# A change to a kernel

A Trainium2 kernel in raw Bass. Each change is traced through the code before it is run; then its result is given, and at the end why.

## The inputs

From the reference program:

~~~python
kernel_name = 'mk_lm_tower_d1_tok_ids768_r4_fb9ed2'
~~~

The reference program's inputs, by name, type and shape:

~~~text
x: int32 [32, 128]
mask_BS_i1_0: int32 [32, 128]
fside_BSS_graph: float32 [32, 128, 128]
L0_tok_tok_emb: float32 [30522, 192]
L0_tok_seg_emb: float32 [2, 192]
L0_tok_pos_emb: float32 [128, 192]
L0_tok_dense_w: float32 [192, 192]
L0_tok_dense_b: float32 [192]
L0_tok_ln_gamma: float32 [192]
L0_tok_ln_beta: float32 [192]
L0_attn_Wq: float32 [192, 768]
L0_attn_bq: float32 [768]
L0_attn_Wk: float32 [192, 768]
L0_attn_bk: float32 [768]
L0_attn_Wv: float32 [192, 768]
L0_attn_bv: float32 [768]
L0_attn_Wo: float32 [768, 192]
L0_attn_bo: float32 [192]
L0_ffn_Wr: float32 [8, 192]
L0_ffn_Wi: float32 [8, 768, 192]
L0_ffn_bi: float32 [8, 768]
L0_ffn_Wo: float32 [8, 192, 768]
L0_ffn_bo: float32 [8, 192]
~~~

## The kernel

This version passes the check below. Parts that the changes do not touch are left out, as marked.

~~~python
import concourse.bass as bass
from concourse import mybir
from contextlib import ExitStack
f32 = mybir.dt.float32
f32r = mybir.dt.float32r
bf16 = mybir.dt.bfloat16
i32 = mybir.dt.int32
u32 = mybir.dt.uint32
ALU = mybir.AluOpType
ACT = mybir.ActivationFunctionType
AX = mybir.AxisListType
P = 128
B, S, D = 32, 128, 192
DC = D // 2
NH, HD = 12, 64
A = NH * HD
HALF = 32
BAND = 2 * HALF + 1
G = 4
NG = B // G
SLOT = HALF + S
PITCH = NH * SLOT
HEAD_PAIRS = ((0, 4), (4, 6))
NE, F = 8, 768
FC = F // P
T = B * S
REGION = T + P
ROW = D + 2
NOWHERE = NE * REGION
TILES = (2 * T + NE * (P - 1)) // P
NO_TOKEN = 2 * T
STEPS = T // P
EARLY, CONSTANTS = 6, 24
KC = 5
TERMS = ((0, 0), (1, 1), (2, 2), (0, 3), (3, 4))
def wait_apart(eng, passed, sem, value):
    if not isinstance(value, int):
        value = eng.to_reg(value)
        eng.wait_ge(passed, 1)
    if not isinstance(value, int) or value > 0:
        eng.wait_ge(sem, value)
def exists(m):
    return not isinstance(m, int) or 0 <= m < B
def wait_count(eng, sem, value):
    if not isinstance(value, int) or value > 0:
        eng.wait_ge(sem, value)
def attention_block(nc, dram, shared):
    route, ident, tile_row, step, filler, row_of, expert_of, end_of = shared
    x_ids, mask, graphT = dram["ids"], dram["mask"], dram["graphT"]
    out, shear, rows = dram["out"], dram["shear"], dram["rows"]
    ctx = ExitStack()
    with ctx:
        def sb(name, shape, dt=f32):
            return ctx.enter_context(nc.sbuf_tensor(name, shape, dt))
        def sem(name):
            return ctx.enter_context(nc.semaphore(name))
# ... lines 57 to 66 left out
        before = sb("before", [P, P], bf16)
# ... lines 68 to 107 left out
        prob = [sb(f"prob{k}", [P, NH, S]) for k in range(4)]
        zeros = prob[3][:].rearrange("p (o h) s -> p o (h s)", o=2)[:, 0, :]
        bias_row = {m: s_[:].rearrange("p (o h) s -> p o (h s)", o=2)[:, o, :]
                    for m, s_, o in (("q", score[0], 0), ("k", score[0], 1), ("v", score[1], 0))}
# ... lines 112 to 154 left out
        offset = sb("offset", [P, TILES])
        row_f = sb("row_f", [P, TILES])
        ps_s = ctx.enter_context(nc.psum_tensor("ps_s", [P, 1024], f32))
        ps_probT = [ctx.enter_context(nc.psum_tensor(f"ps_probT{i}", [P, 512], f32)) for i in range(2)]
        ps_o = ctx.enter_context(nc.psum_tensor("ps_o", [P, 1024], f32))
        ps_a = ctx.enter_context(nc.psum_tensor("ps_a", [P, 512], f32))
        ps_x = ctx.enter_context(nc.psum_tensor("ps_x", [P, 512], f32))
        ps_score = ps_s[:].rearrange("p (o i s) -> p o i s", o=2, s=S)
        ps_qk = [ps_s[:, 0:512], ps_s[:, 512:1024]]
        ps_oT = ps_o[:, 0:A].rearrange("p (c s) -> p c s", s=S)
        ps_attn = ps_o[:, A:A + D]
        ps_logits = ps_x[:, 0:NE]
        ps_rank = ps_x[:, 16:16 + NE]
        ps_total = ps_x[:, 32:32 + NE]
        ps_agg = ps_a[0:DC, 0:2 * S].rearrange("p (c s) -> p c s", s=S)
        ps_x2T = ps_agg
        ps_proj = ps_a[:, 2 * S:2 * S + D]
        ps_v = [ps_a, ps_x]
        emb_in = sem("emb_in")
        dense_in = sem("dense_in")
        const_in = sem("const_in")
        ids_in = sem("ids_in")
        w_in = {m: sem(f"w{m}_in") for m in "qkv"}
        pad_zero = sem("pad_zero")
        setup_pool = sem("setup_pool")
        setup_dve = sem("setup_dve")
        later = sem("later")
        plan = sem("plan")
        raw_in = sem("raw_in")
        raw_hi_done = sem("raw_hi_done")
        raw_lo_done = sem("raw_lo_done")
        split_out = sem("split_out")
        w_hi = sem("w_hi")
        w_lo = sem("w_lo")
        wv_lo = sem("wv_lo")
        graph_in = [sem(f"graph_in{k}") for k in range(G)]
        tok_in = [sem(f"tok_in{k}") for k in range(G)]
        staged = sem("staged")
        seg_done = sem("seg_done")
        emb_done = sem("emb_done")
        agg_mm = sem("agg_mm")
        agg_ev = sem("agg_ev")
        proj_mm = sem("proj_mm")
        h0_done = sem("h0_done")
        h0_rstd = sem("h0_rstd")
        hn_done = sem("hn_done")
        h1_done = sem("h1_done")
        kept = sem("kept")
        h1_stat = sem("h1_stat")
        h1_rstd = sem("h1_rstd")
        x_done = sem("x_done")
        x_lo = sem("x_lo")
        xt_mm = sem("xt_mm")
        xt_ev = sem("xt_ev")
        qk_mm = [sem("qk_mm_even"), sem("qk_mm_odd")]
        qk_ev = [sem("qk_ev_even"), sem("qk_ev_odd")]
        v_mm = [sem("v_mm_low"), sem("v_mm_high")]
# ... lines 212 to 244 left out
        def bcast(row):
            return bass.AP(row.tensor, row.offset, [[0, P]] + list(row.ap))
        def all_heads(stat, w=BAND):
            return stat[:].unsqueeze(2).broadcast_to([P, NH, w])
        def low_part_of(m, raw, eng, done):
            i = "qkv".index(m)
            flat = raw[:].rearrange("p a b -> p (a b)")
            before_this = 3 if m == "k" else 0
            eng.wait_ge(w_hi, 3 * i + 3)
            eng.tensor_tensor(w_split[m][:, 3, :], flat[:, 0:A], w_split[m][:, 0, :].bitcast(f32),
# ... lines 255 to 261 left out
        def _(sp):
# ... lines 263 to 266 left out
            sp.dma_start(seg_diff[:], bcast(dram["seg_emb"][1])).then_inc(emb_in, 16)
            def load_graph(n, k):
                sp.dma_start(graph[k][:], graphT[n]).then_inc(graph_in[k], 16)
            load_graph(0, 0)
            sp.dma_start(w_dense[0:DC], dram["dense_w"].rearrange("(c p) e -> p c e", p=DC)).then_inc(dense_in, 16)
            sp.dma_start(w_dense[DC:DC + 1, 1, :], dram["dense_b"].rearrange("(o n) -> o n", o=1)).then_inc(dense_in, 16)
            load_graph(1, 1)
            sp.dma_start(gamma[:], bcast(dram["ln_gamma"])).then_inc(const_in, 16)
            sp.dma_start(beta[:], bcast(dram["ln_beta"])).then_inc(const_in, 16)
            sp.dma_start(attn_bo[:], bcast(dram["attn_bo"])).then_inc(const_in, 16)
            load_graph(2, 2)
            load_graph(3, 3)
            for m, raw in (("q", qT), ("k", kT), ("v", v)):
                w, flat = dram["w" + m], raw[:].rearrange("p a b -> p (a b)")
                sp.dma_start(flat[:, 0:A], w[0:P]).then_inc(w_in[m], 16)
                sp.dma_start(flat[0:64, A:2 * A], w[P:D]).then_inc(w_in[m], 16)
                sp.dma_start(flat[64:P, A:2 * A], w[0:64]).then_inc(w_in[m], 16)
                sp.dma_start(flat[:, 2 * A:3 * A], w[64:D]).then_inc(w_in[m], 16)
                for p in (64, 96):
                    sp.dma_start(bias_row[m][p:p + 1, :], dram["b" + m].rearrange("(o n) -> o n", o=1)).then_inc(w_in[m], 16)
            sp.dma_start(w_router[:], dram["router"].rearrange("(c p) e -> p c e", p=DC)).then_inc(const_in, 16)
            sp.dma_start(w_o[:], dram["wo"].rearrange("(c p) e -> p c e", p=P)).then_inc(const_in, 16)
            sp.wait_ge(setup_pool, CONSTANTS)
            sp.dma_start(shear[0:P * PITCH].rearrange("(n h m) -> n h m", h=NH, m=SLOT)[:, :, 0:HALF],
                         prob[0][:, :, 0:HALF]).then_inc(pad_zero, 16)
            sp.dma_start(shear[P * PITCH:P * PITCH + HALF].rearrange("(o m) -> o m", o=1),
                         prob[0][0:1, 0, 0:HALF]).then_inc(pad_zero, 16)
            sp.dma_start(dram["w_up"][:, 4, 64:P, :].rearrange("e p f -> p e f"),
                         zeros[0:64].unsqueeze(1).broadcast_to([64, NE, F])).then_inc(pad_zero, 16)
            sp.wait_ge(pad_zero, 48)
            def store_h2(m, k):
                wait_apart(sp, setup_pool, h2_done, 3 * m + 1)
                sp.dma_start(out[bass.ds(m * S, S), :], h2[k % 2][:]).then_inc(out_free[k % 2], 16)
            def shift(c, k):
                wait_apart(sp, setup_pool, score_ev, 2 * c + 2)
                sp.dma_start(shear[0:P * PITCH].rearrange("(n h m) -> n h m", h=NH, m=SLOT)[:, :, HALF:SLOT],
                             score[k % 2][:]).then_inc(shear_out, 16)
                wait_apart(sp, setup_pool, shear_out, 16 * c + 16)
                wait_apart(sp, setup_pool, probT_mm, 3 * c - 9)
                sp.dma_start(prob[k][:, :, 0:BAND],
                             bass.AP(shear.tensor, 0, [[PITCH + 1, P], [SLOT, NH], [1, BAND]])).then_inc(band_in, 16)
            def load_raw(e, c):
                value = 176 * e + 64 * c
                if not isinstance(value, int) or value > 0:
                    wait_apart(sp, setup_pool, split_out, value)
                sp.dma_start(up_raw[0:DC], dram["wi"][bass.ds(e, 1), c * DC:(c + 1) * DC, :].rearrange("o p f -> (o p) f")
                             ).then_inc(raw_in, 16)
                if c:
                    sp.dma_start(up_raw[DC:DC + 1], dram["bi"][bass.ds(e, 1), :]).then_inc(raw_in, 16)
            def store_split(e, c):
                wait_apart(sp, setup_pool, raw_lo_done, 2 * e + c + 1)
                hi, lo = up_hi, up_raw
                if c == 0:
                    parts = ((hi, 0, 96, 0, 0), (hi, 0, 64, 1, 64), (hi, 64, 96, 2, 0), (lo, 0, 96, 3, 0))
                else:
                    parts = ((hi, 0, 32, 0, 96), (hi, 32, 96, 1, 0), (hi, 0, 96, 2, 32), (lo, 0, 32, 3, 96),
                             (lo, 32, 96, 4, 0), (hi, 96, 97, 4, 64), (lo, 96, 97, 4, 96))
                for src, r0, r1, chunk, at in parts:
                    sp.dma_start(dram["w_up"][bass.ds(e, 1), chunk, at:at + r1 - r0, :].rearrange("o p f -> (o p) f"),
                                 src[r0:r1].bitcast(f32)).then_inc(split_out, 16)
            def group(g):
                n = 4 * g
                if exists(n):
                    load_raw(g, 0)
                if exists(n + 4):
                    for k in range(G):
                        wait_apart(sp, setup_pool, agg_mm, n + k + 1)
                        load_graph(n + 4 + k, k)
                for k in range(G):
                    c = n + k
                    if exists(c - 4):
                        store_h2(c - 4, k)
                    if exists(c - 1):
                        wait_apart(sp, setup_pool, band_in, 16 * c)
                    if exists(c):
                        shift(c, k)
                    if exists(n) and k == 2:
                        store_split(g, 0)
                        load_raw(g, 1)
                    if exists(n) and k == 3:
                        store_split(g, 1)
            group(0)
            group(1)
            with sp.Fori(2, NG - 1) as g:
                group(g)
            group(NG - 1)
            group(NG)
            group(NG + 1)
            sp.wait_ge(split_out, 176 * NE)
            for k in range(2):
                sp.wait_ge(out_free[k], 16 * (B // 2 + 1))
        @block.gpsimd
        def _(pool):
            setup = [0]
            def made(ins):
                setup[0] += 1
                ins.then_inc(setup_pool, 1)
                pool.wait_ge(setup_pool, setup[0])
            made(pool.memset(ids[:, B:B + G], 0))
            pool.wait_ge(ids_in, 32)
            pool.tensor_copy(ids4[:], ids[:, 0:G]).then_inc(staged, 1)
            pool.wait_ge(staged, 1)
            def gather(k):
                pool.indirect_dma_start(tok[k][:], None, dram["tok_emb"],
                                        bass.IndirectOffsetOnAxis(ap=ids4[:, k:k + 1], axis=0)).then_inc(tok_in[k], 16)
            for k in range(G):
                gather(k)
            made(pool.memset(seg_i[:, B:B + G], 0))
            made(pool.tensor_copy(seg_f[:], seg_i[:]))
# ... lines 376 to 394 left out
            def rstd0(a):
                rstd(h0_done, 3 * a + 3, h_mv, h_ve, h_rstd, 1e-12, h0_rstd, a)
# ... lines 397 to 401 left out
            def keep(a, k):
                wait_apart(pool, setup_pool, h1_done, 2 * a + 2)
                pool.tensor_tensor(h_res[:, bass.ds(a, 1), :].rearrange("p o d -> p (o d)"), h1[k % 2][:],
                                   attn_bo[:], ALU.add).then_inc(kept, 1)
            def rstd1_(a):
                rstd(h1_stat, 2 * a + 2, mv1, ve1, rstd1, 1e-5, h1_rstd, a)
            def low_part(a, k):
                wait_apart(pool, setup_pool, x_done, 3 * a + 3)
                flat = x_cat[k % 2][:].rearrange("p c s -> p (c s)")
                pool.tensor_tensor(flat[:, D:2 * D], x_full[:], flat[:, 0:D], ALU.subtract).then_inc(x_lo, 1)
            def stage_seg(g):
                wait_apart(pool, setup_pool, seg_done, 4 * g + 4)
                pool.tensor_copy(seg4[:], seg_f[:, bass.ds(4 * g + 4, G)]).then_inc(staged, 1)
                wait_apart(pool, setup_pool, staged, 2 * g + 4)
            def stage_ids(g):
                pool.tensor_copy(ids4[:], ids[:, bass.ds(4 * g + 8, G)]).then_inc(staged, 1)
                wait_apart(pool, setup_pool, staged, 2 * g + 5)
            def subtract_max(n, k):
                wait_apart(pool, setup_pool, max_done, 2 * n + 2)
                band = prob[k][:, :, 0:BAND]
                pool.tensor_tensor(band, band, all_heads(band_max0[k % 2]), ALU.subtract).then_inc(sub_done, 1)
# ... lines 423 to 426 left out
            def rstd2_(n):
                rstd(h2_done, 3 * n + 3, mv2, ve2, rstd2, 1e-5, h2_rstd, n)
            def scatter(n, k):
                wait_apart(pool, setup_pool, placed, 9 * n + 9)
                pool.tensor_copy(row_a[k % 2][:, D + 1:D + 2], token_no[:, bass.ds(n, 1)]).then_inc(row_done, 1)
                wait_apart(pool, setup_pool, rowb_x, n + 1)
                pool.tensor_copy(row_b[k % 2][:, D + 1:D + 2], token_no[:, bass.ds(n, 1)]).then_inc(row_done, 1)
                wait_apart(pool, setup_pool, row_done, 2 * n + 2)
                for row, free, c in ((row_a, rowa_free, 0), (row_b, rowb_free, 1)):
                    pool.indirect_dma_start(rows, bass.IndirectOffsetOnAxis(ap=pos[k % 2][:, c:c + 1], axis=0),
                                            row[k % 2][:], None).then_inc(free[k % 2], 16)
            pool.wait_ge(staged, 2)
# ... lines 439 to 456 left out
            made(pool.memset(prob[0][:, :, 0:HALF], 0.0))
            made(pool.memset(zeros, 0.0))
            assert setup[0] == CONSTANTS
            for k in range(G + 2):
# ... lines 461 to 493 left out
            def group(g):
                n = 4 * g
                a = n + 4
                more = exists(a)
                if more:
                    stage_seg(g)
                for k in range(G):
                    c = n + k
                    first = (0, 1, 3, 3)[k]
                    if exists(c - 1):
                        subtract_max(c - 1, (k + 3) % G)
                    if more and k == 0:
                        embed(a, 0)
                    if more and k:
                        low_part(a + (0, 0, 1, 3)[k], (0, 0, 1, 3)[k])
                    if more and k == 2:
                        affine(a + 2, 2)
                    if exists(c - 5):
                        scatter(c - 5, (k + 3) % G)
                    if more and k < 2:
                        embed(a + k + 1, k + 1)
                        rstd0(a + k)
                        affine(a + k, k)
                    if more and k == 2:
                        rstd1_(a + 2)
                        rstd0(a + 3)
                    if exists(c - 3):
                        rstd2_(c - 3)
                    if more and k == 0:
                        rstd1_(a)
                        keep(a, 0)
                    if more and k == 1:
                        rstd0(a + 2)
                        rstd1_(a + 1)
                        keep(a + 1, 1)
                        embed(a + 3, 3)
                    if more and k == 2:
                        affine(a + 3, 3)
                        keep(a + 2, 2)
                        low_part(a + 2, 2)
                        rstd1_(a + 3)
                        keep(a + 3, 3)
                    if more and k == 3:
                        stage_ids(g)
                        for j in range(G):
                            gather(j)
                    if exists(n) and k in (1, 3):
                        low_raw(g, k // 2)
# ... lines 542 to 554 left out
        def _(act):
            def segment(a, k):
                wait_count(act, emb_done, 2 * a - 3)
                act.activation(seg_part[k % 2][:], seg_diff[:], ACT.Copy, scale=seg4[:, k:k + 1]).then_inc(seg_done, 1)
            def agg(a):
                act.wait_ge(agg_mm, a + 1)
                if not isinstance(a, int) or a:
                    act.wait_ge(proj_mm, a)
                act.activation(aggT[0:DC], ps_agg, ACT.Copy).then_inc(agg_ev, 1)
# ... lines 564 to 574 left out
            def qk(g, t):
                act.wait_ge(qk_mm[0], 6 * g + t + 1)
                j = 2 * t
                dst = (qT if j < 6 else kT)[:, j % 6, :]
                act.activation(dst, ps_qk[0], ACT.Copy).then_inc(qk_ev[0], 1)
            def v_low(n, k):
                act.wait_ge(v_mm[0], n + 1)
                act.activation(v[:, k, 0:A // 2], ps_v[0][:, 0:A // 2], ACT.Copy).then_inc(v_ev[0], 1)
# ... lines 583 to 596 left out
            def prob_t(n, k, u):
                act.wait_ge(probT_mm, 3 * n + u + 1)
                act.activation(probT[:, 4 * u:4 * u + 4, :], ps_probT[(3 * k + u) % 2][:].rearrange("p (h s) -> p h s", s=S),
                               ACT.Copy).then_inc(probT2_ev, 1)
            def fill(n, k):
                act.wait_ge(norm_done, 5 * n + 4)
                act.activation(prob[k][:, :, BAND:S], all_heads(p_zero, S - BAND), ACT.Copy).then_inc(fill_done, 1)
            def high_raw(e, c):
                act.wait_ge(raw_in, 48 * e + (16, 48)[c])
                act.activation(up_hi[0:DC + c], up_raw[0:DC + c], ACT.Copy).then_inc(raw_hi_done, 1)
# ... lines 607 to 614 left out
            def x2_t(n):
                act.wait_ge(x2T_mm, n + 1)
                act.activation(x2T[:], ps_x2T, ACT.Copy).then_inc(x2T_ev, 1)
            def exp_gap(n):
                act.wait_ge(choice, 8 * n + 8)
                act.activation(e_gap[:], gap[:], ACT.Exp).then_inc(e_gap_done, 1)
# ... lines 621 to 630 left out
            agg(2)
            x_t(0, 0)
            high("v", v)
            agg(3)
            x_t(1, 1)
            x_t(2, 2)
            x_t(3, 3)
            for t in range(6):
                qk(0, t)
            def group(g):
                n = 4 * g
                a = n + 4
                more = exists(a)
                for k in range(G):
                    c = n + k
                    first = (0, 1, 3, 3)[k]
                    k1, k2, k3 = (k + 3) % G, (k + 2) % G, (k + 1) % G
                    if more and k == 0:
                        act.wait_ge(staged, 2 * g + 4)
                        segment(a, 0)
                    if more and k < 3:
                        segment(a + k + 1, k + 1)
                    if exists(c):
                        scores(c, k, (0,))
                    if exists(c - 3):
                        prob_t(c - 3, k3, 1)
                    if exists(c):
                        v_low(c, k)
                    if exists(c - 4):
                        x2_t(c - 4)
                    if exists(c):
                        scores(c, k, (1,))
                    if more and k < 3:
                        agg(a + first)
                    if exists(c - 1):
                        exps(c - 1, k1)
                    if exists(c - 3):
                        prob_t(c - 3, k3, 2)
                        o_t(c - 3, 0)
                    if more and k == 3:
                        x_t(a + 2, 2)
                    if exists(c - 3):
                        o_t(c - 3, 1)
                    if more and k:
                        x_t(a + (0, 0, 1, 3)[k], (0, 0, 1, 3)[k])
                    if more and k == 1:
                        agg(a + 2)
                    if more and k == 3:
                        qk(g + 1, 0)
                    if exists(c - 2):
                        fill(c - 2, k2)
                    if exists(c - 4):
                        copy_row(c - 4, k)
                        exp_gap(c - 4)
                    if more and k == 3:
                        for t in range(1, 6):
                            qk(g + 1, t)
                    if exists(n) and k in (0, 2):
                        high_raw(g, k // 2)
            group(0)
            group(1)
            with act.Fori(2, NG - 1) as g:
                group(g)
            group(NG - 1)
            group(NG)
            group(NG + 1)
        @block.vector
        def _(dve):
            def residual(a, k):
                dve.wait_ge(proj_mm, a + 1)
                wait_count(dve, hn_done, a)
                dve.tensor_tensor(h0[:], ps_proj, emb[k % 2][:], ALU.add).then_inc(h0_done, 1)
                dve.wait_ge(h0_done, 3 * a + 1)
                dve.bn_stats(h_stats[:], h0[:]).then_inc(h0_done, 1)
                wait_apart(dve, setup_pool, h0_done, 3 * a + 2)
                dve.bn_aggr(h_mv[:], h_stats[:]).then_inc(h0_done, 1)
            def norm0(a):
                dve.wait_ge(h0_rstd, 2 * a + 2)
                dve.tensor_scalar(hn[:], h0[:], h_mv[:, 0:1], h_rstd[:, 0:1], ALU.subtract, ALU.mult).then_inc(hn_done, 1)
            def stat1(a, k):
                dve.wait_ge(h1_done, 2 * a + 2)
                dve.bn_stats(stats1[:], h1[k % 2][:]).then_inc(h1_stat, 1)
                wait_apart(dve, setup_pool, h1_stat, 2 * a + 1)
                dve.bn_aggr(mv1[:], stats1[:]).then_inc(h1_stat, 1)
            def x_parts(a, k):
                dve.wait_ge(h1_rstd, 2 * a + 2)
                if k >= 2 or not isinstance(a, int):
                    dve.wait_ge(xt_mm, a - 1)
                cat = x_cat[k % 2][:].rearrange("p c s -> p (c s)")
# ... lines 720 to 725 left out
            def qk(g, t):
                dve.wait_ge(qk_mm[1], 6 * g + t + 1)
                j = 2 * t + 1
                dst = (qT if j < 6 else kT)[:, j % 6, :]
                dve.tensor_copy(dst, ps_qk[1]).then_inc(qk_ev[1], 1)
            def v_high(n, k):
                dve.wait_ge(v_mm[1], n + 1)
                dve.tensor_copy(v[:, k, A // 2:A], ps_v[1][:, 0:A // 2]).then_inc(v_ev[1], 1)
# ... lines 734 to 752 left out
            def prob_t(n, k):
                dve.wait_ge(probT_mm, 3 * n + 1)
                dve.tensor_copy(probT[:, 0:4, :], ps_probT[(3 * k) % 2][:].rearrange("p (h s) -> p h s", s=S)).then_inc(probT_ev, 1)
            def residual2(n, k):
                dve.wait_ge(attn_mm, n + 1)
                dve.wait_ge(kept, n + 1)
                dve.wait_ge(out_free[k % 2], 8 * (n - k) + 16 * (k // 2) + 16)
                dve.tensor_tensor(h2[k % 2][:], ps_attn, h_res[:, bass.ds(n, 1), :].rearrange("p o d -> p (o d)"),
                                  ALU.add).then_inc(h2_done, 1)
                dve.wait_ge(h2_done, 3 * n + 1)
# ... lines 763 to 826 left out
            def group(g):
                n = 4 * g
                a = n + 4
                more = exists(a)
                for k in range(G):
                    c = n + k
                    first = (0, 1, 3, 3)[k]
                    k1, k2, k3 = (k + 3) % G, (k + 2) % G, (k + 1) % G
                    if exists(c - 3):
                        prob_t(c - 3, k3)
                    if exists(c - 1):
                        maximum(c - 1, k1)
                    if exists(c - 5):
                        place(c - 5, k1)
                    if exists(c - 4):
                        norm2(c - 4, k)
                    if more and k == 2:
                        norm0(a + 2)
                    if exists(c):
                        v_high(c, k)
                    if more and k:
                        x_parts(a + (0, 0, 1, 3)[k], (0, 0, 1, 3)[k])
                    if exists(c - 2):
                        normalise(c - 2, k2)
                    if more and k == 2:
                        stat1(a + 2, 2)
                    if more and k < 3:
                        residual(a + first, first)
                    if exists(c - 4):
                        choose(c - 4)
                    if more and k == 3:
                        qk(g + 1, 0)
                    if more and k < 3:
                        norm0(a + first)
                    if exists(c - 3):
                        residual2(c - 3, k3)
                    if more and k == 3:
                        qk(g + 1, 1)
                    if more and k == 2:
                        x_parts(a + 2, 2)
                    if more and k == 1:
                        residual(a + 2, 2)
                    if more and k < 3:
                        stat1(a + first, first)
                    if more and k == 3:
                        for t in range(2, 6):
                            qk(g + 1, t)
# ... lines 874 to 885 left out
            def per_expert(t_):
                return t_[:].unsqueeze(1).broadcast_to([P, TILES, NE])
            dve.wait_ge(later, 8)
            dve.wait_ge(rank_free, B + 1)
            step_of(dve.tensor_copy(end_of[:], route[:]))
            step_of(dve.tensor_tensor(count[:], route[:], base[:], ALU.subtract))
            step_of(dve.tensor_tensor(over[:], count[:].unsqueeze(2).broadcast_to([P, NE, STEPS]),
                                      step[:].unsqueeze(1).broadcast_to([P, NE, STEPS]), ALU.is_gt))
            step_of(dve.tensor_reduce(tiles[:], over[:], AX.X, ALU.add))
            step_of(dve.tensor_copy(upto[0][:], tiles[:]))
# ... lines 896 to 899 left out
            step_of(dve.tensor_scalar(jump[:], tiles[:], float(-P), float(REGION), ALU.mult, ALU.add))
            step_of(dve.tensor_tensor(passed, tile_no[:].unsqueeze(2).broadcast_to([P, TILES, NE]),
                                      per_expert(upto[3]), ALU.is_ge))
            step_of(dve.tensor_reduce(owner[:], passed, AX.X, ALU.add))
            step_of(dve.tensor_scalar(expert_of[:], owner[:], float(NE - 1), None, ALU.min))
            step_of(dve.tensor_tensor(jumps, passed, per_expert(jump), ALU.mult))
            step_of(dve.tensor_reduce(offset[:], jumps, AX.X, ALU.add))
# ... lines 907 to 909 left out
        def _(pe):
# ... lines 911 to 926 left out
            def turn_x(a, k, c=None):
                pe.wait_ge(x_lo, a + 1)
                wait_count(pe, xt_ev, a)
                if c is not None:
                    pe.wait_ge(v_ev[1], c + 1)
                    if exists(c - 4):
                        pe.wait_ge(choice, 8 * c - 31)
                for c in range(4):
                    mm = pe.transpose(ps_x[:, c * S:(c + 1) * S], x_cat[k % 2][:, c, :], ident[:])
                mm.then_inc(xt_mm, 1)
            def qk(g, j):
                bank, t = j % 2, j // 2
                if t == 0:
                    pe.wait_ge(xt_ev, 4 * g + 4)
                if t:
                    pe.wait_ge(qk_ev[bank], 6 * g + t)
                elif not isinstance(g, int) or g:
                    pe.wait_ge(score_ev, 8 * g)
                m = "q" if j < 6 else "k"
                for i, (cx, cw) in enumerate(TERMS):
                    mm = pe.matmul(ps_qk[bank], w_split[m][:, cw, (j % 6) * P:(j % 6 + 1) * P], xT[:, cx, :],
                                   start=i == 0, stop=i == KC - 1)
                mm.then_inc(qk_mm[bank], 1)
# ... lines 950 to 965 left out
            def scores(g, k, u):
                n = 4 * g + k
                if k == 0 and u == 0:
                    pe.wait_ge(qk_ev[0], 6 * g + 6)
                    pe.wait_ge(qk_ev[1], 6 * g + 6)
                else:
                    pe.wait_ge(score_ev, 2 * n + u)
                i0, i1 = HEAD_PAIRS[u]
# ... lines 974 to 978 left out
            def turn_prob(n, k, u):
                i = 3 * k + u
                if u == 2:
                    pe.wait_ge(probT_ev, n + 1)
                else:
                    wait_count(pe, probT2_ev, 2 * n - 1 + u)
                if u == 0:
# ... lines 986 to 989 left out
                mm.then_inc(probT_mm, 1)
            def weigh(n, k, u):
                if u == 0:
                    pe.wait_ge(probT_ev, n + 1)
                else:
                    pe.wait_ge(probT2_ev, 2 * n + u)
                if u == 0:
                    pe.wait_ge(v_ev[0], n + 1)
                    pe.wait_ge(v_ev[1], n + 1)
                if u == 2:
                    wait_count(pe, h2_done, 3 * n - 2)
                for h in range(4 * u, 4 * u + 4):
                    r = 64 * (h % 2)
                    mm = pe.matmul(ps_oT[r:r + 64, h // 2, :], v[:, k, h * HD:(h + 1) * HD], probT[:, h, :],
                                   start=True, stop=True)
                if u:
                    mm.then_inc(oT_mm, 1)
# ... lines 1007 to 1047 left out
            def group(g):
                n = 4 * g
                a = n + 4
                more = exists(a)
                for k in range(G):
                    c = n + k
                    first = (0, 1, 3, 3)[k]
                    k3 = (k + 1) % G
                    mixed = [a + j for j in (0, 1, 3, 4)] if more else [B] * 4
                    turned = [a + j for j in (0, 0, 1, 2)] if more else [B] * 4
                    if exists(c - 3):
                        turn_prob(c - 3, k3, 0)
                        turn_prob(c - 3, k3, 1)
                    if exists(c):
                        scores(g, k, 0)
                    if exists(c - 5):
                        rank(c - 5)
                    if exists(c):
                        values_low(c, k, mixed[k])
                    if exists(c - 3):
                        weigh(c - 3, k3, 0)
                    if exists(c):
                        values_high(c, k, turned[k])
                    if exists(c - 4):
                        turn_x2(c - 4, k, mixed[k])
                    if exists(c):
                        scores(g, k, 1)
                    if more and k < 3:
                        mix(a + first, first, c)
                    if exists(c - 3):
                        turn_prob(c - 3, k3, 2)
                    if exists(c - 4):
                        router(c - 4, turned[k])
                    if exists(c - 3):
                        weigh(c - 3, k3, 1)
                    if more and k < 3:
                        project(a + first)
                    if more and k == 3:
                        turn_x(a + 2, 2, c)
                    if exists(c - 3):
                        weigh(c - 3, k3, 2)
                    if more and k:
                        turn_x(a + (0, 0, 1, 3)[k], (0, 0, 1, 3)[k], c)
                    if more and k == 3:
                        qk(g + 1, 0)
                        qk(g + 1, 1)
                    if exists(c - 3):
                        output(c - 3)
                    if more and k == 1:
                        mix(a + 2, 2, c)
                        project(a + 2)
                    if more and k == 3:
                        for j in range(2, 12):
                            qk(g + 1, j)
# ... lines 1102 to 1108 left out
def expert_block(nc, dram, shared):
    route, ident, tile_row, step, filler, row_of, expert_of, end_of = shared
    out, rows = dram["out"], dram["rows"]
    ctx = ExitStack()
    with ctx:
        def sb(name, shape, dt=f32):
            return ctx.enter_context(nc.sbuf_tensor("ffn_" + name, shape, dt))
        def sem(name):
            return ctx.enter_context(nc.semaphore("ffn_" + name))
# ... lines 1118 to 1120 left out
        RING = 4
# ... lines 1122 to 1129 left out
        ps_xT = ctx.enter_context(nc.psum_tensor("ps_xT", [P, 512], f32))
        ps_h = [ctx.enter_context(nc.psum_tensor(f"ps_h{k}", [P, 1024], f32)) for k in range(2)]
        ps_hT = ctx.enter_context(nc.psum_tensor("ps_hT", [P, 1024], f32))
        ps_y = ctx.enter_context(nc.psum_tensor("ps_y", [P, 512], f32))
# ... lines 1134 to 1152 left out
        def load_expert(eng, e):
            eng.dma_start(w_in[:, e].bitcast(f32), dram["w_up"][e].rearrange("c p f -> p c f")).then_inc(w_in_sem[e], 16)
            eng.dma_start(w_out[:, e], dram["wout"][e].rearrange("(c p) n -> p c n", p=P)).then_inc(w_in_sem[e], 16)
        def fill_rows(eng, experts):
            for e in experts:
                at = eng.value_load(end_of[0:1, e:e + 1], min_val=0, max_val=NE * REGION - P)
                eng.dma_start(rows[bass.ds(at, P), :], filler[:]).then_inc(filled, 16)
        @block.sync
        def _(sp):
            sp.sem_inc(started, 1)
            load_expert(sp, 0)
            sp.dma_start(out_b[:], bass.AP(dram["bo"].tensor, 0, [[0, P], [D, NE], [1, D]])).then_inc(b_ready, 16)
            fill_rows(sp, range(0, NE, 2))
            sp.dma_start(rows[NOWHERE:NOWHERE + P, :], filler[:]).then_inc(filled, 16)
            sp.wait_ge(filled, 16 * (NE + 1))
            def load(t, k):
                at = sp.value_load(row_of[0:1, bass.ds(t, 1)], min_val=0, max_val=NOWHERE)
                sp.dma_start(x[k][:], rows[bass.ds(at, P), :]).then_inc(x_in[k], 16)
            for k in range(RING):
                load(k, k)
            for e in range(2, NE):
                load_expert(sp, e)
            with sp.Fori(0, TILES // RING - 1) as r:
                for k in range(RING):
                    t = RING * r + k
                    wait_apart(sp, started, y_done, 3 * t + 3)
                    load(t + RING, k)
            for t in range(TILES // RING * RING, TILES):
                sp.wait_ge(y_done, 3 * (t - RING) + 3)
                load(t, t % RING)
        @block.gpsimd
        def _(pool):
            for e in range(NE):
                pool.wait_ge(w_in_sem[e], 32)
                pool.sem_inc(w_ready, 1)
            def add(t, k):
                wait_apart(pool, started, y_done, 3 * t + 3)
                pool.indirect_dma_start(out, bass.IndirectOffsetOnAxis(ap=token[k][:], axis=0), yw[k][:], None,
                                        bounds_check=T - 1, oob_is_err=False, compute_op=ALU.add).then_inc(added, 16)
                wait_apart(pool, started, added, 16 * t + 16)
            with pool.Fori(0, TILES // 2) as r:
                for k in range(2):
                    add(2 * r + k, k)
            add(TILES - 1, (TILES - 1) % 2)
        @block.scalar
        def _(act):
            load_expert(act, 1)
            fill_rows(act, range(1, NE, 2))
            def split(t, k, kx):
                act.wait_ge(x_in[kx], 16 * (t // RING) + 16 if isinstance(t, int) else 4 * (t - kx) + 16)
                wait_count(act, xT_mm, t - 1)
                cat = x_cat[k][:].rearrange("p c s -> p (c s)")
                act.activation(cat[:, 0:D].bitcast(f32r), x[kx][:, 0:D], ACT.Copy).then_inc(x_hi, 1)
                act.activation(cat[:, 2 * D:2 * D + 64].bitcast(f32r), x[kx][:, P:D], ACT.Copy).then_inc(x_hi, 1)
            def x_t(t, k):
                act.wait_ge(xT_mm, t + 1)
                act.activation(xT[k][:], ps_xT[:].rearrange("p (c s) -> p c s", s=P), ACT.Copy).then_inc(xT_ev, 1)
            def gelu(t, k):
                act.wait_ge(h_mm, t + 1)
                act.activation(h[k][:], ps_h[k][:, 0:F], ACT.Gelu).then_inc(gelu_done, 1)
            act.wait_ge(made_d, 4)
            split(0, 0, 0)
            split(1, 1, 1)
            x_t(0, 0)
            x_t(1, 1)
            split(2, 0, 2)
            gelu(0, 0)
            def turn(t, k, kx):
                gelu(t, k)
                x_t(t + 1, 1 - k)
                split(t + 2, k, kx)
            with act.Fori(0, (TILES - 3) // 4) as r:
                for k in range(4):
                    turn(4 * r + 1 + k, (k + 1) % 2, (k + 3) % 4)
            for t in range((TILES - 3) // 4 * 4 + 1, TILES - 2):
                turn(t, t % 2, (t + 2) % 4)
            gelu(TILES - 2, (TILES - 2) % 2)
            x_t(TILES - 1, (TILES - 1) % 2)
            gelu(TILES - 1, (TILES - 1) % 2)
        @block.vector
        def _(dve):
            for k in range(2):
                dve.memset(x_cat[k][:, 3, 64:P], 0.0).then_inc(made_d, 1)
                dve.wait_ge(made_d, 2 * k + 1)
                dve.memset(x_cat[k][:, 3, 64:P:32], 1.0).then_inc(made_d, 1)
            def low(t, k, kx):
                dve.wait_ge(x_hi, 2 * t + 2)
                cat = x_cat[k][:].rearrange("p c s -> p (c s)")
                dve.tensor_tensor(cat[:, D:2 * D], x[kx][:, 0:D], cat[:, 0:D], ALU.subtract).then_inc(x_lo, 1)
            def h_t(t):
                for half in range(2):
                    dve.wait_ge(hT_mm, 2 * t + half + 1)
                    c0, c1 = ((0, 4), (4, 6))[half]
                    dve.tensor_copy(hT[:, c0:c1, :], ps_hT[:, c0 * P:c1 * P].rearrange("p (c s) -> p c s", s=P)).then_inc(hT_ev, 1)
            def finish(t, k, kx):
                e = dve.value_load(expert_of[0:1, bass.ds(t, 1)], min_val=0, max_val=NE - 1)
                dve.wait_ge(y_mm, t + 1)
                dve.tensor_tensor(y[k][:], ps_y[:, k * 256:k * 256 + D],
                                  out_b[:, bass.ds(e, 1), :].rearrange("p o n -> p (o n)"), ALU.add).then_inc(y_done, 1)
                dve.wait_ge(y_done, 3 * t + 1)
                if not isinstance(t, int) or t >= 2:
                    dve.wait_ge(added, 16 * t - 16)
                dve.tensor_scalar(yw[k][:], y[k][:], x[kx][:, D:D + 1], None, ALU.mult).then_inc(y_done, 1)
                dve.tensor_copy(token[k][:], x[kx][:, D + 1:D + 2]).then_inc(y_done, 1)
            low(0, 0, 0)
            low(1, 1, 1)
            dve.wait_ge(b_ready, 16)
            for t in range(4):
                h_t(t)
                low(t + 2, t % 2, (t + 2) % 4)
                finish(t, t % 2, t % 4)
            with dve.Fori(1, (TILES - 2) // 4) as r:
                for k in range(4):
                    t = 4 * r + k
                    h_t(t)
                    low(t + 2, k % 2, (k + 2) % 4)
                    finish(t, k % 2, k)
            for t in range((TILES - 2) // 4 * 4, TILES):
                h_t(t)
                if t + 2 < TILES:
                    low(t + 2, t % 2, (t + 2) % 4)
                finish(t, t % 2, t % 4)
        @block.tensor
        def _(pe):
            def turn_x(t, k):
                pe.wait_ge(x_lo, t + 1)
                wait_count(pe, xT_ev, t)
                for c in range(4):
                    mm = pe.transpose(ps_xT[:, c * P:(c + 1) * P], x_cat[k][:, c, :], ident[:])
                mm.then_inc(xT_mm, 1)
            def up(t, k):
                e = pe.value_load(expert_of[0:1, bass.ds(t, 1)], min_val=0, max_val=NE - 1)
                pe.wait_ge(w_ready, e + 1)
                pe.wait_ge(xT_ev, t + 1)
                for c0, c1 in ((0, 512), (512, F)):
                    for i, (cx, cw) in enumerate(TERMS):
                        mm = pe.matmul(ps_h[k][:, c0:c1], xT[k][:, cx, :],
                                       w_in[:, bass.ds(e, 1), cw, c0:c1].rearrange("p o f -> p (o f)"),
                                       start=i == 0, stop=i == KC - 1)
                mm.then_inc(h_mm, 1)
            def turn_h(t, k):
                for half, (c0, c1) in enumerate(((0, 4), (4, 6))):
                    if half == 0:
                        pe.wait_ge(gelu_done, t + 1)
                    for c in range(c0, c1):
                        mm = pe.transpose(ps_hT[:, c * P:(c + 1) * P], h[k][:, c * P:(c + 1) * P], ident[:])
                    mm.then_inc(hT_mm, 1)
            def down(t, k):
                e = pe.value_load(expert_of[0:1, bass.ds(t, 1)], min_val=0, max_val=NE - 1)
                for c in range(FC):
                    if c in (0, 4):
                        pe.wait_ge(hT_ev, 2 * t + (1 if c == 0 else 2))
                    mm = pe.matmul(ps_y[:, k * 256:k * 256 + D], hT[:, c, :],
                                   w_out[:, bass.ds(e, 1), c, :].rearrange("p o n -> p (o n)"),
                                   start=c == 0, stop=c == FC - 1)
                mm.then_inc(y_mm, 1)
            turn_x(0, 0)
            turn_x(1, 1)
            up(0, 0)
            def turn(t, k):
                turn_h(t - 1, k)
                up(t, (k + 1) % 2)
                turn_x(t + 1, k)
                down(t - 1, k)
            for t in (1, 2, 3, 4):
                turn(t, (t - 1) % 2)
            with pe.Fori(0, (TILES - 3 - 4) // 4) as r:
                for k in range(4):
                    turn(4 * r + 5 + k, k % 2)
            for t in range(5 + (TILES - 3 - 4) // 4 * 4, TILES - 1):
                turn(t, (t - 1) % 2)
            turn_h(TILES - 2, (TILES - 2) % 2)
            up(TILES - 1, (TILES - 1) % 2)
            down(TILES - 2, (TILES - 2) % 2)
            turn_h(TILES - 1, (TILES - 1) % 2)
            down(TILES - 1, (TILES - 1) % 2)
def tower(nc, dram):
    with ExitStack() as ctx:
        def sb(name, shape, dt=f32):
            return ctx.enter_context(nc.sbuf_tensor(name, shape, dt))
        shared = [sb("route", [P, NE]), sb("ident", [P, P]), sb("tile_row", [P, TILES]), sb("step", [P, STEPS]),
                  sb("filler", [P, ROW]), sb("row_of", [P, TILES], i32), sb("expert_of", [P, TILES], i32),
                  sb("end_of", [P, NE], i32)]
        attention_block(nc, dram, shared)
        expert_block(nc, dram, shared)
def kernel(x, mask_BS_i1_0, fside_BSS_graph, L0_tok_tok_emb, L0_tok_seg_emb, L0_tok_pos_emb, L0_tok_dense_w,
           L0_tok_dense_b, L0_tok_ln_gamma, L0_tok_ln_beta, L0_attn_Wq, L0_attn_bq, L0_attn_Wk, L0_attn_bk,
           L0_attn_Wv, L0_attn_bv, L0_attn_Wo, L0_attn_bo, L0_ffn_Wr, L0_ffn_Wi, L0_ffn_bi, L0_ffn_Wo, L0_ffn_bo):
    import numpy as np
    import concourse.bacc as bacc
    from concourse import mybir as mb
    from concourse.bass_utils import run_bass_kernel_spmd
    def turned(a, *axes):
        return np.ascontiguousarray(np.transpose(np.asarray(a), axes))
    def as_is(a):
        return np.ascontiguousarray(np.asarray(a))
    arrays = {
        "ids": turned(x, 1, 0), "mask": turned(mask_BS_i1_0, 1, 0), "graphT": turned(fside_BSS_graph, 0, 2, 1),
        "tok_emb": as_is(L0_tok_tok_emb), "seg_emb": as_is(L0_tok_seg_emb), "pos_emb": as_is(L0_tok_pos_emb),
        "dense_w": as_is(L0_tok_dense_w), "dense_b": as_is(L0_tok_dense_b), "ln_gamma": as_is(L0_tok_ln_gamma),
        "ln_beta": as_is(L0_tok_ln_beta), "wq": as_is(L0_attn_Wq), "bq": as_is(L0_attn_bq), "wk": as_is(L0_attn_Wk),
        "bk": as_is(L0_attn_bk), "wv": as_is(L0_attn_Wv), "bv": as_is(L0_attn_bv), "wo": as_is(L0_attn_Wo),
        "attn_bo": as_is(L0_attn_bo), "router": turned(L0_ffn_Wr, 1, 0), "wi": turned(L0_ffn_Wi, 0, 2, 1),
        "bi": as_is(L0_ffn_bi), "wout": turned(L0_ffn_Wo, 0, 2, 1), "bo": as_is(L0_ffn_bo),
    }
    nc = bacc.Bacc("TRN2", target_bir_lowering=False, num_devices=1)
    dram = {n: nc.dram_tensor(f"in_{n}", a.shape, mb.dt.from_np(a.dtype), kind="ExternalInput").ap()
            for n, a in arrays.items()}
    dram["out"] = nc.dram_tensor("out_rows", (T, D), f32, kind="ExternalOutput").ap()
    dram["shear"] = nc.dram_tensor("shear", (P * PITCH + HALF,), f32, kind="Internal").ap()
    dram["w_up"] = nc.dram_tensor("w_up", (NE, KC, P, F), f32, kind="Internal").ap()
    dram["rows"] = nc.dram_tensor("rows", (NOWHERE + P, ROW), f32, kind="Internal").ap()
    tower(nc, dram)
    r = run_bass_kernel_spmd(nc, [{f"in_{n}": a for n, a in arrays.items()}], core_ids=[0])
    return r.results[0]["out_rows"].reshape(B, S, D)
~~~

## The check

Each version is built for the chip and then run in the instruction-level simulator with its race detector on. The run must end, and the outputs must be finite and agree with the reference within bounds. A version can fail by a data race, a semaphore race, a deadlock, NaN or inf, wrong values, a read of memory that it has not written, or a refusal by the build. The simulator fills memory that was never written with NaN and refuses most reads of bytes that still belong to an earlier tile.

## Change 1, to the kernel above

~~~diff
--- before.py
+++ after.py
@@ -180,6 +180,7 @@
         setup_dve = sem("setup_dve")
         later = sem("later")
         plan = sem("plan")
+        zeros_out = sem("zeros_out")
         raw_in = sem("raw_in")
         raw_hi_done = sem("raw_hi_done")
         raw_lo_done = sem("raw_lo_done")
@@ -292,8 +293,8 @@
             sp.dma_start(shear[P * PITCH:P * PITCH + HALF].rearrange("(o m) -> o m", o=1),
                          prob[0][0:1, 0, 0:HALF]).then_inc(pad_zero, 16)
             sp.dma_start(dram["w_up"][:, 4, 64:P, :].rearrange("e p f -> p e f"),
-                         zeros[0:64].unsqueeze(1).broadcast_to([64, NE, F])).then_inc(pad_zero, 16)
-            sp.wait_ge(pad_zero, 48)
+                         zeros[0:64].unsqueeze(1).broadcast_to([64, NE, F])).then_inc(zeros_out, 16)
+            sp.wait_ge(pad_zero, 32)
             def store_h2(m, k):
                 wait_apart(sp, setup_pool, h2_done, 3 * m + 1)
                 sp.dma_start(out[bass.ds(m * S, S), :], h2[k % 2][:]).then_inc(out_free[k % 2], 16)
@@ -303,6 +304,8 @@
                              score[k % 2][:]).then_inc(shear_out, 16)
                 wait_apart(sp, setup_pool, shear_out, 16 * c + 16)
                 wait_apart(sp, setup_pool, probT_mm, 3 * c - 9)
+                if isinstance(c, int) and c == 3:
+                    sp.wait_ge(zeros_out, 16)
                 sp.dma_start(prob[k][:, :, 0:BAND],
                              bass.AP(shear.tensor, 0, [[PITCH + 1, P], [SLOT, NH], [1, BAND]])).then_inc(band_in, 16)
             def load_raw(e, c):
@@ -326,8 +329,6 @@
                                  src[r0:r1].bitcast(f32)).then_inc(split_out, 16)
             def group(g):
                 n = 4 * g
-                if exists(n):
-                    load_raw(g, 0)
                 if exists(n + 4):
                     for k in range(G):
                         wait_apart(sp, setup_pool, agg_mm, n + k + 1)
@@ -338,13 +339,12 @@
                         store_h2(c - 4, k)
                     if exists(c - 1):
                         wait_apart(sp, setup_pool, band_in, 16 * c)
+                    if exists(c - 2) and k % 2 == 0:
+                        store_split(*((g, 0) if k else (g - 1, 1)))
                     if exists(c):
                         shift(c, k)
-                    if exists(n) and k == 2:
-                        store_split(g, 0)
-                        load_raw(g, 1)
-                    if exists(n) and k == 3:
-                        store_split(g, 1)
+                    if exists(c) and k % 2 == 0:
+                        load_raw(g, k // 2)
             group(0)
             group(1)
             with sp.Fori(2, NG - 1) as g:
@@ -656,6 +656,8 @@
                         prob_t(c - 3, k3, 1)
                     if exists(c):
                         v_low(c, k)
+                    if exists(n) and k in (1, 3):
+                        high_raw(g, k // 2)
                     if exists(c - 4):
                         x2_t(c - 4)
                     if exists(c):
@@ -685,8 +687,6 @@
                     if more and k == 3:
                         for t in range(1, 6):
                             qk(g + 1, t)
-                    if exists(n) and k in (0, 2):
-                        high_raw(g, k // 2)
             group(0)
             group(1)
             with act.Fori(2, NG - 1) as g:
@@ -1254,24 +1254,26 @@
                     dve.wait_ge(added, 16 * t - 16)
                 dve.tensor_scalar(yw[k][:], y[k][:], x[kx][:, D:D + 1], None, ALU.mult).then_inc(y_done, 1)
                 dve.tensor_copy(token[k][:], x[kx][:, D + 1:D + 2]).then_inc(y_done, 1)
+            def turn(t, k):
+                low(t + 2, k % 2, (k + 2) % 4)
+                h_t(t)
+                finish(t - 1, (k - 1) % 2, (k - 1) % 4)
             low(0, 0, 0)
             low(1, 1, 1)
             dve.wait_ge(b_ready, 16)
-            for t in range(4):
-                h_t(t)
-                low(t + 2, t % 2, (t + 2) % 4)
-                finish(t, t % 2, t % 4)
+            low(2, 0, 2)
+            h_t(0)
+            for t in range(1, 4):
+                turn(t, t % 4)
             with dve.Fori(1, (TILES - 2) // 4) as r:
                 for k in range(4):
-                    t = 4 * r + k
-                    h_t(t)
-                    low(t + 2, k % 2, (k + 2) % 4)
-                    finish(t, k % 2, k)
-            for t in range((TILES - 2) // 4 * 4, TILES):
+                    turn(4 * r + k, k)
+            for t in range((TILES - 2) // 4 * 4, TILES - 2):
+                turn(t, t % 4)
+            for t in range(TILES - 2, TILES):
                 h_t(t)
-                if t + 2 < TILES:
-                    low(t + 2, t % 2, (t + 2) % 4)
-                finish(t, t % 2, t % 4)
+                finish(t - 1, (t - 1) % 2, (t - 1) % 4)
+            finish(TILES - 1, (TILES - 1) % 2, (TILES - 1) % 4)
         @block.tensor
         def _(pe):
             def turn_x(t, k):
@@ -1280,8 +1282,9 @@
                 for c in range(4):
                     mm = pe.transpose(ps_xT[:, c * P:(c + 1) * P], x_cat[k][:, c, :], ident[:])
                 mm.then_inc(xT_mm, 1)
-            def up(t, k):
-                e = pe.value_load(expert_of[0:1, bass.ds(t, 1)], min_val=0, max_val=NE - 1)
+            def expert(t):
+                return pe.value_load(expert_of[0:1, bass.ds(t, 1)], min_val=0, max_val=NE - 1)
+            def up(t, k, e):
                 pe.wait_ge(w_ready, e + 1)
                 pe.wait_ge(xT_ev, t + 1)
                 for c0, c1 in ((0, 512), (512, F)):
@@ -1297,8 +1300,7 @@
                     for c in range(c0, c1):
                         mm = pe.transpose(ps_hT[:, c * P:(c + 1) * P], h[k][:, c * P:(c + 1) * P], ident[:])
                     mm.then_inc(hT_mm, 1)
-            def down(t, k):
-                e = pe.value_load(expert_of[0:1, bass.ds(t, 1)], min_val=0, max_val=NE - 1)
+            def down(t, k, e):
                 for c in range(FC):
                     if c in (0, 4):
                         pe.wait_ge(hT_ev, 2 * t + (1 if c == 0 else 2))
@@ -1308,12 +1310,13 @@
                 mm.then_inc(y_mm, 1)
             turn_x(0, 0)
             turn_x(1, 1)
-            up(0, 0)
+            up(0, 0, expert(0))
             def turn(t, k):
+                e_down, e_up = expert(t - 1), expert(t)
                 turn_h(t - 1, k)
-                up(t, (k + 1) % 2)
+                up(t, (k + 1) % 2, e_up)
                 turn_x(t + 1, k)
-                down(t - 1, k)
+                down(t - 1, k, e_down)
             for t in (1, 2, 3, 4):
                 turn(t, (t - 1) % 2)
             with pe.Fori(0, (TILES - 3 - 4) // 4) as r:
@@ -1322,10 +1325,10 @@
             for t in range(5 + (TILES - 3 - 4) // 4 * 4, TILES - 1):
                 turn(t, (t - 1) % 2)
             turn_h(TILES - 2, (TILES - 2) % 2)
-            up(TILES - 1, (TILES - 1) % 2)
-            down(TILES - 2, (TILES - 2) % 2)
+            up(TILES - 1, (TILES - 1) % 2, expert(TILES - 1))
+            down(TILES - 2, (TILES - 2) % 2, expert(TILES - 2))
             turn_h(TILES - 1, (TILES - 1) % 2)
-            down(TILES - 1, (TILES - 1) % 2)
+            down(TILES - 1, (TILES - 1) % 2, expert(TILES - 1))
 def tower(nc, dram):
     with ExitStack() as ctx:
         def sb(name, shape, dt=f32):
~~~

### Trace

1. The hunks in order.
 - `zeros_out` is a new semaphore.
 - The zero store into `w_up[:, 4, 64:P, :]` increments it, and the `pad_zero` wait drops from 48 to 32.
 - `shift` waits `zeros_out` >= 16 at c == 3, before the band load into `prob[3]`.
 - On SP, `store_split` moves in front of `shift` two steps after its load, and `load_raw` moves behind `shift` at k = 0, 2.
 - On ACT, `high_raw` moves from the end of k = 0, 2 to after `v_low` at k = 1, 3.
 - In the expert DVE, `turn` runs `low(t+2)`, `h_t(t)`, `finish(t-1)`. Before it was `h_t(t)`, `low(t+2)`, `finish(t)`.
 - In the expert PE, expert numbers are loaded early and passed to `up` and `down`.

2. `zeros` is the first six heads of `prob[3]`. Its first overwrite in the printed lines is the band load of `shift(3, 3)`. SP reaches `sp.wait_ge(zeros_out, 16)` just ahead of it, with c a Python integer in `group(0)`. That covers the read of `zeros`. `pad_zero` has two increments left, 32 in all, and both read `prob[0]`, which is waited for before `shift(0, 0)`.

3. Does the zero store race with `store_split` in DRAM? `store_split(e, 1)` writes chunk 4 rows 64 and 96, inside the zeroed rows. `store_split(0, 0)` at c = 2 writes chunks 0 to 3 only. `store_split(0, 1)` now sits at g = 1, k = 0, after the c = 3 wait. The `zeros_out` line orders these.

4. Counts of `split_out`: part 0 has 4 stores (64), part 1 has 7 (112), 176 per expert. `load_raw(g, 0)` waits 176g, and at c = 4g the stores of `(g-1, 1)` were issued just before. `load_raw(g, 1)` waits 176g + 64, after `store_split(g, 0)` at k = 2. For g = 8, k = 0, `exists(30)` holds and `store_split(7, 1)` runs. At g = 8, k = 2, `exists(32)` is false. The final 176 * 8 is reached. `up_raw` and `up_hi` are refilled only behind these waits.

5. Can SP, ACT and Pool lock each other? ACT at step 4g+1 waits `raw_in` 48g + 16 from `load_raw(g, 0)`, issued at SP step 4g. That needs `raw_lo_done` 2g, from Pool at the end of step 4g-1, whose high part comes from ACT mid step 4g-1. SP at 4g+2 needs `raw_lo_done` 2g + 1, from Pool at the end of step 4g+1. Pool's `embed(a+3, 3)` there may need `segment(a+3, 3)` at the start of ACT step 4g+2. ACT gets there without band 4g+2, since `exps` at 4g+1 handles item 4g. ACT 4g+3 then waits for the load SP issued at 4g+2, which needs only scores of 4g+2. In the printed lines every edge points to an earlier step. The bodies of `low_raw`, `embed` and `exps` are left out or partly so, and are not judged.

6. Expert DVE bounds. TILES = 9208 // 128 = 71. Integer turns are t = 1..3, the loop r = 1..16 gives t = 4..67, then t = 68. After that come `h_t(69)`, `finish(68)`, `h_t(70)`, `finish(69)`, `finish(70)`. `low` covers 0..70, each once. At k = 0, `(k-1) % 2` is 1 and `(k-1) % 4` is 3, the right slots for t-1 = 3.

7. Does `low(t+2)` first deadlock? It needs `split(t+2)`, which needs `gelu(t)`, so `up(t)`, and `x_t(t+1)`, so `turn_x(t+1)`, which waits for `low(t+1)`, one DVE turn back. `split(t+2)` also needs the row load gated by `y_done` 3(t-2)+3, from `finish(t-2)`, also one turn back. At t = 2 that is load 4 behind `finish(0)`, done in `turn(1)`. `low(2)` before `h_t(0)` is met because ACT does `split(2, 0, 2)` before `gelu(0, 0)`. Progress holds.

8. `hT` is single. `h_t(t)` now overwrites it before `finish(t-1)` has waited for `y_mm` t. Is `down(t-1)` still reading? `h_t(t)` waits `hT_mm` 2t+1, incremented by `turn_h(t)`, which PE issues after `down(t-1)`. The Trainium skill, in "TensorE: Matmul & The Clock Gate", states that matmuls start and complete in program order, so that read is finished.

9. PE registers: `expert(t-1)` and `expert(t)` are read from `expert_of`, which the expert phase does not write. The values given to `down` and `up` match their tiles, and the final calls match too.

10. Now `ps_y`, [P, 512] fp32, which is 2048 bytes, one bank. Tile t uses columns `k*256` to `k*256 + D`: both parities share the bank. `finish(t-1)` reads one half on DVE, while `down(t)` writes the other half on PE. What orders them? In the old order `down(t)` waited `hT_ev` 2t+1, incremented by `h_t(t)`, which DVE issued after `finish(t-1)` with its wait on `y_done`. In the new order `h_t(t)` precedes `finish(t-1)`, so `hT_ev` no longer carries that.

11. Other paths from `finish(t-1)` to `down(t)`, with t = 1. PE does `turn_h(1)` (gelu_done 2), `up(2)` (xT_ev 3), `turn_x(3)` (x_lo 4, xT_ev 3), `down(1)` (hT_ev 3 and 4). `low(3)` and `h_t(1)` both come before `finish(0)` in DVE `turn(1)`. The ring load behind `finish(0)` is row 4, feeding `turn_x(4)`, after `down(1)` was released by its own waits. `w_ready` counts weights only. So `finish(0)` reading columns 0..191 and `down(1)` writing columns 256..447 are unordered. In the middle, t = 40: `finish(39)` gates row 43, feeding `turn_x(43)`, too late for `down(40)`. At the end, `finish(69)` and `down(70)` are likewise open.

12. Same-half reuse is a separate matter: `down(t+1)` waits for `h_t(t+1)`, issued after `finish(t-1)`, so the bytes are safe. The bank is not. "PSUM — Partial Sum Buffer" in the Trainium skill says two engines on one bank and quadrant collide even at disjoint columns, and asks for guarding by bank. The 10 matmuls of `up(t+1)` often delay `down(t)`, but that is timing and not a wait. The printed code elsewhere does keep banks apart, as in `weigh` waiting for `h2_done` before writing the bank that holds `ps_attn`.

13. Weighing: the SP, ACT and `zeros` moves close on printed waits, and `hT` closes on PE order. One fault remains, the `ps_y` bank shared by a DVE read and a PE write with no semaphore path, from `finish(0)` against `down(1)` onward. The forecast is a PSUM bank conflict reported as a data race. The doubt is whether the detector flags disjoint columns when the actual timing seldom overlaps.

Verdict before the run: it fails with a data race (chance of passing: 27 in 100).

### Result

The version failed with a data race.

~~~text
PsumBankConflict: PSUM bank conflict (core 0): DVE READ(ps_y) and the earlier PE WRITE(ps_y) both use PSUM bank 7, partitions 0-31, and nothing orders them: the earlier instruction is PE instruction #2657 and engine DVE is only synchronized with PE instructions through #2642.
Prior Instruction I-7640 :  PE Matmult out=[dt.float32@ps_y_set+256:[[512, 128], [1, 192]]] in=[dt.float32@ffn_w_out_set:R[PE_tmp_7638][[9216, 128], [1, 192]], dt.float32@ffn_hT_set:[[768, 128], [1, 128]]] start_tensor_calc=True stop_tensor_calc=False tile_size=(128, 128) tile_position=(0, 0) 
Current Instruction I-6913 : DVE TensorTensor out=[dt.float32@ffn_y0_set:[[192, 128], [1, 192]]] in=[dt.float32@ps_y_set:[[512, 128], [1, 192]], dt.float32@ffn_out_b_set:R[DVE_tmp_6918][[1536, 128], [1, 192]]] op=AluOpType.add  update:S[ffn_y_done]++1
~~~

## Trying a fix

Steps 10 to 12 found this: the DVE read of `ps_y` columns 0..191 is `finish`, and the PE write at +256 is an odd tile's `down`. PE #2657 lies past #2642, DVE's last synchronized point. `down(t)` needs a wait for the read in `finish(t-1)`.

~~~diff
--- before.py
+++ after.py
@@ -1302,4 +1302,5 @@
                     mm.then_inc(hT_mm, 1)
             def down(t, k, e):
+                wait_count(pe, y_done, 3 * t - 2)
                 for c in range(FC):
                     if c in (0, 4):
~~~

`finish(t-1)` raises `y_done` to 3t-2 with its bank read, so every later `down(t)` write follows it; t = 0 skips the wait. DVE needs only `down(t-1)`, `turn_h(t)` and `turn_x(t+1)` first, all earlier on PE, so no cycle appears. Later increments follow a DVE wait for that same count. The remaining risks are one more register value in the PE loop and a second fault that the bank conflict hid; both look small. Chance of passing: 90 in 100.

The patched version passed the check.

The run confirms that the wait on `y_done` at 3t-2 closes the bank fault and that no hidden one shows; the patched version was not run on a chip. It cures the fault and gives up the overlap of `down(t)` with that read. DVE issues both halves of `h_t(t)` before the read, so the first four matmuls of `down(t)` no longer overlap the second half's copy either. "needs only" is too narrow: DVE also waits for `added` from earlier tiles and, through `low(t+2)`, for the load of row t+2, which waits for nothing later than `finish(t-2)`. Restoring `finish` ahead of `h_t` would undo part of the change.

## Why change 1 failed

The rule that decides the case is that accesses by two engines to one PSUM bank and quadrant must be ordered, even at disjoint columns. It comes from the message and from the PSUM page of the Trainium skill. Before the change, DVE's program order, `finish(t-1)` ahead of `h_t(t)`, protected these lines. By the PSUM page a chip would raise `PSUM_COLLISION` and could return wrong data if the two overlap (not run).

The trace in hindsight. The forecast was right. Steps 10 and 11 decided it. Recounted: TILES 71, loop tiles 4 to 67, 176 counts of `split_out` per expert from 11 stores, columns 256 to 447; all hold.

Step 5 is false in "every edge points to an earlier step". Its own case has Pool in step 4g+1 possibly needing `segment(a+3, 3)` from ACT step 4g+2, a later one. Its "needs only scores of 4g+2" is too narrow: that load also stands behind SP's waits for `split_out` at 176g + 64 and for `probT_mm`. That step also rested on the bodies of `embed`, `low_raw` and `exps`, which are left out or partly so. In step 12, "often delay" is a timing guess.

The result settles the doubt about disjoint columns: the checker flags them. The trace named no second fault, and the patched version showed none.

To carry over. When a consumer is moved behind another operation on the same engine, check whether that operation's semaphore had also been ordering the consumer's PSUM read against the next write to the same bank. Compare banks and quadrants there, since disjoint columns do not separate two engines.
